# A change to a kernel

A Trainium2 kernel in raw Bass. Each change is traced through the code before it is run; then its result is given, and at the end why.

## The inputs

From the reference program:

~~~python
kernel_name = 'mk_adaln_d2_jaxref_r8_c07ac4'
~~~

The reference program's inputs, by name, type and shape:

~~~text
L0_attn_x: float32 [4, 512, 256]
L0_attn_w0: float32 [2, 128, 128]
L0_attn_w1: float32 [2, 128, 128]
L0_attn_w2: float32 [2, 128, 128]
L0_attn_W_qkv: float32 [256, 768]
L0_attn_W_lr: float32 [256, 6]
L0_attn_b_lr: float32 [6]
L0_attn_W_proj: float32 [256, 256]
L0_attn_onorm_w: float32 [128]
L0_ffn_SU_ug: float32 [256]
L0_ffn_SU_dp: float32 [1024]
L0_ffn_Wscale_ug: float32 [2048]
L0_ffn_Wscale_dp: float32 [256]
L0_ffn_W_up: float32 [1024, 256]
L0_ffn_W_gate: float32 [1024, 256]
L0_ffn_W_down: float32 [256, 1024]
L0_c: float32 [4, 256]
L0_wmod: float32 [256, 1536]
L1_attn_Wqkv: float32 [256, 3136]
L1_attn_Wk_up: float32 [64, 768]
L1_attn_Wv_up: float32 [64, 512]
L1_attn_Wo: float32 [2048, 256]
L1_ffn_switch_w: float32 [8, 65536]
L1_ffn_switch_b: float32 [8]
L1_ffn_w1: float32 [8, 16, 16]
L1_ffn_b1: float32 [8, 16]
L1_ffn_w2: float32 [8, 16, 16]
L1_ffn_b2: float32 [8, 16]
L1_ffn_w3: float32 [256, 256]
L1_ffn_b3: float32 [256]
L1_c: float32 [4, 256]
L1_wmod: float32 [256, 1536]
~~~

## The kernel

This version passes the check below. Parts that the changes do not touch are left out, as marked.

~~~python
from contextlib import ExitStack
import numpy as np
import concourse.bass as bass
from concourse import mybir
ALU = mybir.AluOpType
ACT = mybir.ActivationFunctionType
AX_X = mybir.AxisListType.X
F32 = mybir.dt.float32
BF16 = mybir.dt.bfloat16
P = 128
B, L, D = 4, 512, 256
KT = D // P
HD = 128
H = D // HD
C = 64
NCH = L // C
PAIRS = B // 2
NT = B * L // P
INTER = 1024
MT = INTER // P
LN_EPS = 1e-5
BASE_LR_INV = float(np.log(np.expm1(0.01)))
NH, NKV, LORA, ROPE, NOPE, DV = 16, 4, 64, 64, 128, 128
# ... lines 24 to 34 left out
SHIFT_A, SCALE_A, GATE_A, SHIFT_B, SCALE_B, GATE_B = range(6)
class Beside:
    def sync(self, sp):
        pass
    def tensor(self, pe, n):
        pass
    def scalar(self, act, n):
        pass
    def vector(self, dve, n):
        pass
    def gpsimd(self, pool):
        pass
class Chip:
# ... lines 48 to 65 stand in the diff
    k.ones = k.sbuf("ones", [P, P])
    k.mod = [k.sbuf(f"modT{l}", [P, 6 * KT, B]) for l in range(2)]
# ... lines 68 to 163 stand in the diff
    chunks = k.hT[:].rearrange("p k b l -> p k (b l)").rearrange("p k (t b c) -> p k t b c", t=NCH, b=B)
    with ExitStack() as scope:
        stats = k.sbuf(f"{name}_stats", [P, NT, 6], stack=scope)
        mv = k.sbuf(f"{name}_mv", [P, NT, 2], stack=scope)
        var = k.sbuf(f"{name}_var", [P, NT], stack=scope)
# ... lines 169 to 186 stand in the diff
                        dve.wait_ge(stats_done, NT * before + 4 * g + v + 1)
                        nc.vector.bn_aggr(mv[:, 4 * g + v, :], stats[:, 4 * g + v, :]).then_inc(mv_done, 1)
                    dve.wait_ge(mv_done, NT * before + 4 * g + 4)
                    nc.vector.tensor_scalar(var[:, 4 * g:4 * g + 4], mv[:, 4 * g:4 * g + 4, 1], LN_EPS, None, ALU.add)\
                        .then_inc(var_done, 1)
                sums(0)
                for g, tiles in enumerate(groups):
                    if g + 1 < 4:
                        sums(g + 1)
                    beside.vector(dve, g)
                    dve.wait_ge(rstd_done, 4 * before + g + 1)
                    if g >= 2:
                        dve.wait_ge(turned, 2 * 4 * before + 2 * (g - 1))
                    for v, n in enumerate(tiles):
                        nc.vector.tensor_scalar(xn[:, g % 2, v, :], x_tiles[n], mv[:, 4 * g + v, 0:1], rstd[:, 4 * g + v:4 * g + v + 1],
                                                ALU.subtract, ALU.mult).then_inc(xn_done, 1)
# ... lines 203 to 208 stand in the diff
                        .then_inc(rstd_done, 1)
                beside.gpsimd(pool)
            @block.tensor
# ... lines 212 to 217 stand in the diff
                            pe.wait_ge(taken, 2 * 4 * before + 2 * (g - 2) + kt + 1)
                        for v in range(4):
                            mm = nc.tensor.transpose(bank[2 * (g % 2) + kt][:, P * v:P * v + P],
                                                     xn[:, g % 2, v, P * kt:P * kt + P], k.eye[:])
                        mm.then_inc(turned, 1)
                beside.tensor(pe, 4)
            @block.scalar
            def _(act):
                for g in range(4):
                    beside.scalar(act, g)
                    for kt in range(KT):
                        act.wait_ge(turned, 2 * 4 * before + 2 * g + kt + 1)
# ... lines 230 to 236 stand in the diff
                                if by_chunks:
                                    to = chunks[:, kt, 4 * u:4 * u + 4, b, :]
                                else:
                                    to = k.hT[:, kt, b, 4 * C * u:4 * C * u + 4 * C].rearrange("p (v c) -> p v c", v=4)
                                op = nc.scalar.activation(
                                    to, v[:, :, j, :], ACT.Identity, scale=scale[:, s, b:b + 1], bias=shift[:, h, b:b + 1])
                        else:
                            op = nc.scalar.activation(k.hT[:, kt, g, :], src[:], ACT.Identity,
# ... lines 245 to 307 stand in the diff
    Q = 2 * 3
    W = U * HD
    PH = 10
    G, GT, A, AA, Y, YT, A1, AA1, X2, WN = range(PH)
    ca_b2 = NS_C * NS_A / (NS_B * NS_B)
    MQ = [3 * j + m for m in range(3) for j in range(2)]
# ... lines 314 to 325 stand in the diff
        qkv = sb("qkv", [P, PAIRS, 6, HD])
        sq = sb("qk_square", [P, PAIRS, 4, HD])
        ss_qk, n_qk, r_qk = (sb(n, [P, PAIRS * 4]) for n in ("ss_qk", "n_qk", "r_qk"))
        kl0, kl2, vl1 = (sb(n, [P, PAIRS, H, HD]) for n in ("k_lr0", "k_lr2", "v_lr1"))
        qT, qT_next = sb("qT", [P, PAIRS, H, P]), sb("qT_next", [P, PAIRS, H, P])
        kT, vT = sb("kT", [P, PAIRS, H, P]), sb("vT", [P, PAIRS, H, P])
        s_g, s_u, dgba, dhbm, hid, hb_s, t_1, d_g = (sb(n, [P, PAIRS, H, HD]) for n in (
# ... lines 333 to 335 left out
        w_sq = sb("w_sq", [P, Q, W])
        g_rows, w_rows = (sb(n, [P, Q * U]) for n in ("g_rows", "w_rows"))
        g_ss, g_norm, g_normp = (sb(n, [P, Q * U], BF16) for n in ("g_ss", "g_norm", "g_norm_eps"))
        g_r = sb("g_r", [P, Q * U])
        w_n, w_ne, w_i, w_f = (sb(n, [P, Q * U]) for n in ("w_n", "w_ne", "w_i", "w_f"))
        s_o, h_o = sb("out_sigmoid", [P, U * P]), sb("out_silu", [P, U * P])
        hid_o = sb("out_hidden", [P, PAIRS, H, P])
        o_sq = sb("o_sq", [P, W])
        o_ss, o_ms, o_rt, o_r = (sb(n, [P, U]) for n in ("o_ss", "o_ms", "o_root", "o_r"))
# ... lines 345 to 351 stand in the diff
                 "g_rooted", "g_step", "w_squared", "w_reduced", "w_rooted", "w_step", "w_scaled_dve", "w_scaled_pool",
                 "w_scaled_act", "out_summed", "out_sig", "out_silued", "out_hidden", "o_summed", "o_squared", "o_reduced",
                 "o_mean", "o_rooted", "o_inverted", "o_normed", "o_turned", "oT_taken", "proj_summed", "proj_gated_s", "x_added")
        s = {n: k.sem(f"fw_{n}") for n in names}
        made = [k.sem(f"matrices_made{q}") for q in range(Q)]
        taken = [k.sem(f"matrices_taken{q}") for q in range(Q)]
        scaler = {0: "w_scaled_dve", 1: "w_scaled_pool", 2: "w_scaled_act"}
        def bc(ap, n, f):
            return ap.unsqueeze(2).to_broadcast([P, n, f])
        def flat(x, q):
# ... lines 362 to 391 stand in the diff
                for i in range(PAIRS):
                    for kt in range(KT):
                        mm = nc.tensor.matmul(bank[4 + i][:], h_chunk[:, kt, P * i:P * i + P], w_qkv[:, kt, 0:2 * D],
                                              start=(kt == 0), stop=(kt == KT - 1))
                    mm.then_inc(s["qk_summed"], 1)
            def project_v(c):
# ... lines 398 to 401 left out
                mm.then_inc(s["v_summed"], 1)
# ... lines 403 to 413 left out
            def gates(t, first):
                pe.wait_ge(s["qk_taken"], PAIRS * (t + 1))
                pe.wait_ge(s["v_taken"], t + 1)
                if not first:
                    for q in range(Q):
                        pe.wait_ge(taken[q], PH * t)
# ... lines 420 to 475 left out
            def step(t, first=False, last=False):
                def mats(x, q):
                    return [x[:, q, HD * u:HD * u + HD] for u in range(U)]
                def begin(q, ph):
                    pe.wait_ge(taken[q], PH * t + ph)
                def turn(ph, src):
                    for q in range(Q):
                        begin(q, ph)
                        out = bank[q][:, 0:W // 2].bitcast(BF16)
                        for u in range(U):
                            mm = nc.tensor.transpose(out[:, HD * u:HD * u + HD], mats(src, q)[u], k.eye_bf[:])
                        mm.then_inc(made[q], 1)
# ... lines 488 to 499 left out
                if not last:
# ... lines 501 to 504 left out
                    pe.wait_ge(s["qk_acted"], PAIRS * (t + 2))
# ... lines 506 to 509 left out
                if not last:
                    pe.wait_ge(s["v_acted"], t + 2)
                pe.wait_ge(s["g_reduced"], Q * (t + 1))
                nc.tensor.matmul(bank[7][:, 0:Q * U], k.ones[:], g_rows[:], start=True, stop=True).then_inc(s["g_total"], 1)
# ... lines 514 to 556 left out
        def act_program(act):
# ... lines 558 to 589 left out
            def step(t, first=False, last=False):
                def take(ph, out, scale=1.0, half=False):
                    for q in (MQ if ph == G else range(Q)):
                        act.wait_ge(made[q], PH * t + ph + 1)
                        src = bank[q][:, 0:W // 2].bitcast(BF16) if half else bank[q][:]
# ... lines 595 to 654 left out
        def dve_program(dve):
            def copy_h(c):
                if isinstance(c, int):
                    src = tokens[:, :, B * C * c:B * C * c + B * C]
                else:
                    src = tokens[:, :, bass.ds(c * (B * C), B * C)]
                nc.vector.tensor_copy(h_chunk[:], src).then_inc(s["h_copied"], 1)
# ... lines 662 to 718 left out
                    nc.vector.tensor_tensor(s_u[:, i], gh[:, :, 0, :], s_g[:, i], ALU.mult).then_inc(s["silu_done"], 1)
# ... lines 720 to 728 left out
            def step(t, first=False, last=False):
                def scaled(ph, out, half):
                    for q in range(Q):
                        dve.wait_ge(made[q], PH * t + ph + 1)
                        src = bank[q][:, 0:W // 2].bitcast(BF16) if half else bank[q][:]
# ... lines 734 to 813 left out
        def pool_program(pool):
# ... lines 815 to 835 left out
            def step(t, first=False, last=False):
# ... lines 837 to 869 left out
        for half in range(2):
            for i in range(PAIRS):
                sp.dma_start(k.xb[C * half:C * half + C, 2 * i + j], k.x[C * j:C * j + C, half::2, i, :]).then_inc(k.x_moved, 16)
def stage_ffn(k):
    nc, I, bank = k.nc, k.ins, k.bank
    HALF = INTER // 2
# ... lines 876 to 878 left out
    with ExitStack() as scope:
        def sb(name, shape, dtype=F32):
            return k.sbuf(name, shape, dtype, stack=scope)
# ... lines 882 to 889 left out
        with ExitStack() as prep:
            raw, fly = (k.sbuf(n, [P, 2, KT, INTER], stack=prep) for n in ("ug_raw", "ug_butterfly"))
# ... lines 892 to 898 left out
                def sync(self, sp):
                    for dst, name in loads:
                        sp.dma_start(dst, I[name]).then_inc(f_in, 16)
                    move_to_rows(k, sp)
# ... lines 903 to 957 left out
        silu = sb("ffn_silu", [P, 2, L])
        act_t = sb("ffn_act", [P, MT, L])
        gated = sb("ffn_gated", [P, 2, 2, D])
        with nc.Block() as block:
            @block.sync
            def _(sp):
                sp.sem_inc(act_made, 2)
                sp.sem_inc(down_made, 1)
                sp.sem_inc(added, 1)
                for dst, name in k.attn_loads:
                    sp.dma_start(dst[:], I[name]).then_inc(k.attn_in, 16)
# ... lines 969 to 987 left out
            def _(act):
                with act.Fori(0, B) as b:
                    for m in range(MT):
                        act.wait_ge(ug_made, MT * b + m + 1)
                        nc.scalar.activation(silu[:, m % 2, :], bank[2 * (m % 2) + 1][:], ACT.Silu, scale=ws_gate[:, m:m + 1])\
                            .then_inc(silu_made, 1)
            @block.vector
            def _(dve):
                with dve.Fori(0, B) as b:
# ... lines 997 to 1004 left out
                    gate = k.gates[0][:, bass.ds(b, 1), :].to_broadcast([P, 2, D])
# ... lines 1006 to 1009 left out
            def _(pool):
                pool.wait_ge(k.x_moved, 16 * 8)
                with pool.Fori(0, B) as b:
                    for h in range(2):
                        pool.wait_ge(gated_made, 2 * b + h + 1)
                        tile = k.xb[:, bass.ds(b, 1), 2 * h:2 * h + 2, :].rearrange("p a q d -> p (a q) d")
                        nc.gpsimd.tensor_tensor(tile, tile, gated[:, h], ALU.add).then_inc(added, 1)
# ... lines 1017 to 1021 left out
def stage_attention(k):
    nc, I, bank = k.nc, k.ins, k.bank
# ... lines 1024 to 1027 left out
    with ExitStack() as scope:
        def sb(name, shape, dtype=F32):
            return k.sbuf(name, shape, dtype, stack=scope)
# ... lines 1031 to 1043 left out
            def sync(self, sp):
                for dst, name in loads:
                    sp.dma_start(dst[:], I[name]).then_inc(tables_in, 16)
# ... lines 1047 to 1065 left out
            def scalar(self, act, n):
                for m in shares[n]:
                    act.wait_ge(absorbed, m + 1)
                    if m < 4:
                        op = nc.scalar.activation(w_abs[:, m // 2, 4 * (m % 2):4 * (m % 2) + 4, :].rearrange("p a b -> p (a b)"),
                                                  bank[4 + m % 4][:], ACT.Copy, scale=QK_SCALE)
                    else:
                        op = nc.scalar.activation(w_vo[:, 2 * (m - 4):2 * (m - 4) + 2, :].rearrange("p a b -> p (a b)"),
                                                  bank[4 + m % 4][:], ACT.Copy)
                    op.then_inc(absorbed_taken, 1)
            def vector(self, dve, n):
                if n == 4:
                    dve.wait_ge(tables_in, 16 * len(loads))
                    nc.vector.tensor_copy(mask_bf[:], mask[:])
# ... lines 1080 to 1114 left out
        with nc.Block() as block:
            @block.tensor
            def _(pe):
# ... lines 1118 to 1134 left out
                def turn(b, u):
                    q = units[u][2]
                    pe.wait_ge(s["exped"], NU * b + u + 1)
                    for j in range(q + 1):
                        mm = nc.tensor.transpose(bank[5 + u % 2][:, P * j:P * j + P], probs[:, u % 3, P * j:P * j + P], k.eye[:])
                    mm.then_inc(s["turned"], 1)
# ... lines 1141 to 1217 left out
            def _(act):
# ... lines 1219 to 1222 left out
                def take_rows(b, p):
                    act.wait_ge(s["rows_turned"], NP * b + p + 1)
                    if p == 0 and not first(b):
                        act.wait_ge(s["proj_made"], 2 * b)
                    nc.scalar.activation(oT[:, p, :], bank[0][:], ACT.Copy).then_inc(s["oT_taken"], 1)
# ... lines 1228 to 1236 left out
                def units_of(b):
                    for st in range(NU + LW):
                        p, r = divmod(st, UN)
                        if st < NU:
# ... lines 1241 to 1243 left out
                            nc.scalar.activation(probs[:, st % 3, 0:n], score_bank[st % 3][:, 0:n], ACT.Exp,
                                                 bias=neg_max[:, st % 3:st % 3 + 1], accum_out=den[:, h, q:q + 1]).then_inc(s["exped"], 1)
# ... lines 1246 to 1252 left out
            def _(dve):
# ... lines 1254 to 1258 left out
                def rope_sin(j):
                    to = j ^ 1
# ... lines 1261 to 1309 left out
                def finish(b):
                    gate = k.gates[1][:, bass.ds(b, 1), :].to_broadcast([P, 2, D]) if not isinstance(b, int) \
# ... lines 1312 to 1320 left out
            def _(pool):
# ... lines 1322 to 1347 left out
def stage_experts(k):
    nc, I, bank = k.nc, k.ins, k.bank
    S = P // FH
    BE = B * E
    with ExitStack() as scope:
        def sb(name, shape, dtype=F32):
            return k.sbuf(name, shape, dtype, stack=scope)
# ... lines 1355 to 1361 left out
        before = sb("before", [P, E, E])
        scratch = sb("route_products", [P, KT, ROUTE])
        part = sb("route_parts", [P, BE])
# ... lines 1365 to 1380 left out
        e_in, step, summed, exped = (k.sem(f"moe_{n}") for n in ("in", "step", "route_summed", "route_exped"))
# ... lines 1382 to 1384 left out
        def spread(ap, shape, axis):
            return ap.unsqueeze(axis).to_broadcast(shape)
        ins = [(sw, "switch_w"), (sw_b, "switch_b"), (w12[0], "expert_w1"), (w12[1], "expert_w2"), (b12[0], "expert_b1"),
               (b12[1], "expert_b2"), (w3, "w3"), (b3, "b3"), (blocks, "blocks"), (before, "before")]
        sel = []
        with nc.Block() as block:
            @block.sync
            def _(sp):
                for dst, name in ins:
                    sp.dma_start(dst[:], I[name]).then_inc(e_in, 16)
            @block.vector
            def _(dve):
                n = [0]
                def done(op):
                    n[0] += 1
                    op.then_inc(step, 1)
                    dve.wait_ge(step, n[0])
# ... lines 1402 to 1435 left out
            def _(pe):
                pe.wait_ge(step, BE)
                nc.tensor.matmul(bank[0][:, 0:BE], k.ones[:], part[:], start=True, stop=True).then_inc(summed, 1)
            @block.scalar
            def _(act):
                act.wait_ge(step, BE + 3)
                nc.scalar.activation(prob[:], logit[:], ACT.Exp).then_inc(exped, 1)
            @block.gpsimd
            def _(pool):
                pool.wait_ge(e_in, 16 * len(ins))
                nc.gpsimd.tensor_tensor(xg[:], k.gates[2][:], spread(b3[:], [P, B, D], 1), ALU.mult).then_inc(b3_gated, 1)
                pool.wait_ge(b3_gated, 1)
                for b in range(B):
                    nc.gpsimd.tensor_tensor(k.xb[:, b], k.xb[:, b], spread(xg[:, b], [P, QT, D], 1), ALU.add).then_inc(x_ready, 1)
        items = [(b, kt) for b in range(B) for kt in range(KT)]
        with nc.Block() as block:
            @block.tensor
            def _(pe):
# ... lines 1454 to 1488 left out
            def _(act):
                for n, (b, kt) in enumerate(items):
                    for c in range(2):
                        act.wait_ge(up_made, 2 * n + c + 1)
                        if n >= 1:
                            act.wait_ge(down_made, n)
                        nc.scalar.activation(gel[:, c, :], bank[c][:], ACT.Gelu, bias=bias1[:, c, b:b + 1]).then_inc(gelu_done, 1)
            @block.vector
            def _(dve):
                def out(b):
                    for h in range(2):
                        dve.wait_ge(out_made, 2 * b + h + 1)
                        nc.vector.tensor_tensor(gated[:, b, 2 * h:2 * h + 2, :],
                                                bank[4 + 2 * (b % 2) + h][:].rearrange("p (q d) -> p q d", q=2),
                                                spread(k.gates[2][:, b], [P, 2, D], 1), ALU.mult).then_inc(out_gated, 1)
# ... lines 1504 to 1511 left out
            def _(pool):
                for b in range(B):
                    pool.wait_ge(out_gated, 2 * (b + 1))
                    nc.gpsimd.tensor_tensor(gated[:, b], gated[:, b], k.xb[:, b], ALU.add).then_inc(out_done, 1)
            @block.sync
            def _(sp):
                for b in range(B):
                    sp.wait_ge(out_done, b + 1)
                    sp.dma_start(k.out[b].rearrange("(q p) d -> p q d", p=P), gated[:, b]).then_inc(stored, 16)
                sp.wait_ge(stored, 16 * B)
def build(nc, ins, out):
# ... lines 1523 to 1532 stand in the diff
        stage_attention(k)
        stage_layernorm(k, "ln1b", k.row_tiles, 1, SHIFT_B, by_pairs=False)
        stage_experts(k)
def sylvester(n):
    h = np.ones((1, 1), np.float32)
    while len(h) < n:
        h = np.block([[h, h], [h, -h]])
    return h.astype(np.float32)
def rope_tables():
    inv = (1.0 / 10000.0 ** (np.arange(0, ROPE, 2, dtype=np.float32) / np.float32(ROPE))).astype(np.float32)
    angle = np.outer(np.tile(inv, 2), np.arange(L, dtype=np.float32)).astype(np.float32)
    sign = np.repeat(np.array([-1.0, 1.0], np.float32), ROPE // 2)[:, None]
# ... lines 1545 to 1552 left out
def lay_out(a):
    def rows(w):
        return w.reshape(-1, P, w.shape[1]).transpose(1, 0, 2)
    g = {n: np.asarray(v) for n, v in a.items()}
    ins = {}
# ... lines 1558 to 1602 left out
def kernel(**inputs):
# ... lines 1604 to 1607 left out
    ins = {n: nc.dram_tensor(f"in_{n}", v.shape, mybir.dt.from_np(v.dtype), kind="ExternalInput").ap() for n, v in arrays.items()}
# ... lines 1609 to 1612 left out
~~~

## The check

Each version is built for the chip and then run in the instruction-level simulator with its race detector on. The run must end, and the outputs must be finite and agree with the reference within bounds. A version can fail by a data race, a semaphore race, a deadlock, NaN or inf, wrong values, a read of memory that it has not written, or a refusal by the build. The simulator fills memory that was never written with NaN and refuses most reads of bytes that still belong to an earlier tile. The race detector takes semaphore waits and drains, with what follows from them, as order. Queue order serves between TensorE's matmuls and transposes, except in the row-tile case below; on another engine it does not order a compute instruction's write after an earlier compute instruction's read, whatever the distance. It also counts as data races, when nothing orders them, two engines on one PSUM bank and 32-partition quadrant, reads included; two matmuls from different row tiles of one tiling mode into one bank and quadrant; and two Pool instructions in which different Q7 cores both read or both write the same 16 partitions, the cores being counted from each operand's start partition. A wait on an engine's compute instruction covers its earlier compute instructions. Most reads of SBUF or PSUM bytes last written under another tensor's name are refused, padding included.

## Change 1, to the kernel above

~~~diff
--- before.py
+++ after.py
@@ -48,18 +48,18 @@
     def __init__(self, nc, stack, ins, out):
         self.nc, self.stack, self.ins, self.out = nc, stack, ins, out
         self.norms = 0
-        self.norm_sems = {}
+        self.shared_sems = {}
     def sbuf(self, name, shape, dtype=F32, stack=None):
         return (stack or self.stack).enter_context(self.nc.sbuf_tensor(name, shape, dtype))
-    def norm_sem(self, name):
-        if name not in self.norm_sems:
-            self.norm_sems[name] = self.sem(f"norm_{name}")
-        return self.norm_sems[name]
+    def shared_sem(self, name):
+        if name not in self.shared_sems:
+            self.shared_sems[name] = self.sem(name)
+        return self.shared_sems[name]
     def sem(self, name):
         return self.stack.enter_context(self.nc.semaphore(name))
-def stage_load_and_modulate(k):
-    nc, I = k.nc, k.ins
+def allocate_residents(k):
     k.x = k.sbuf("x_pairs", [P, NCH, PAIRS, D])
+    k.pair_tiles = [k.x[:, n // PAIRS, n % PAIRS, :] for n in range(NT)]
     k.hT = k.sbuf("hT", [P, KT, B, L])
     k.eye = k.sbuf("eye", [P, P])
     k.eye_bf = k.sbuf("eye_bf", [P, P], BF16)
@@ -68,96 +68,92 @@
     k.scale1 = [k.sbuf(f"scale1T{l}", [P, 6 * KT, B]) for l in range(2)]
     k.gate_pairs = k.sbuf("gate_pairs", [P, PAIRS, D])
     k.gates = [k.sbuf(f"gate{g}", [P, B, D]) for g in range(3)]
-    k.half = k.sbuf("half", [P, 32])
-    k.neg_half = k.sbuf("neg_half", [P, 32])
-    with ExitStack() as scope:
-        cT = [k.sbuf(f"cT{l}", [P, KT, B], stack=scope) for l in range(2)]
-        sc = [k.sbuf(f"silu_c{l}", [P, KT, B], stack=scope) for l in range(2)]
-        sc_pairs = k.sbuf("silu_c_pairs", [P, KT, B, C], stack=scope)
-        sc_rows = [k.sbuf(f"silu_c_rows{l}", [P, KT, B, P], stack=scope) for l in range(2)]
-        wmod = [k.sbuf(f"wmod{l}", [P, KT, 6 * D], stack=scope) for l in range(2)]
-        g_raw = k.sbuf("g_raw", [P, 3 * B + PAIRS, D], stack=scope)
-        g_sign = k.sbuf("g_sign", [P, 3 * B + PAIRS, D], stack=scope)
-        x_in, c_in, wmod_in, eye_in = (k.sem(n) for n in ("x_in", "c_in", "wmod_in", "eye_in"))
-        k.x_in = x_in
-        consts_set, silu_done, silu_spread = (k.sem(n) for n in ("consts_set", "silu_done", "silu_spread"))
-        mod_summed, mod_taken, gate_step = (k.sem(n) for n in ("mod_summed", "mod_taken", "gate_step"))
-        gate_summed = k.sem("gate_summed")
-        gate_taken = k.sem("gate_taken")
-        bank = k.bank
-        groups = [(0, GATE_A, None, PAIRS, 0)] + [(l, part, sc_rows[l], B, PAIRS + B * g) for g, (l, part) in
-                                                  enumerate(((0, GATE_B), (1, GATE_A), (1, GATE_B)))]
-        with nc.Block() as block:
-            @block.sync
-            def _(sp):
-                for l in range(2):
-                    sp.dma_start(cT[l][:], I[f"cT{l}"]).then_inc(c_in, 16)
-                for l in range(2):
-                    sp.dma_start(wmod[l][:], I[f"wmod{l}"]).then_inc(wmod_in, 16)
-                sp.dma_start(k.eye[:], I["eye"]).then_inc(eye_in, 16)
-                sp.dma_start(k.x[:], I["x"]).then_inc(x_in, 16)
-            @block.scalar
-            def _(act):
-                act.wait_ge(c_in, 32)
-                for l in range(2):
-                    nc.scalar.activation(sc[l][:], cT[l][:], ACT.Silu).then_inc(silu_done, 1)
-            @block.gpsimd
-            def _(pool):
-                nc.gpsimd.memset(k.ones[:], 1.0).then_inc(consts_set, 1)
-                nc.gpsimd.memset(k.half[:], 0.5).then_inc(consts_set, 1)
-                nc.gpsimd.memset(k.neg_half[:], -0.5).then_inc(consts_set, 1)
-            @block.vector
-            def _(dve):
-                dve.wait_ge(eye_in, 16)
-                nc.vector.tensor_copy(k.eye_bf[:], k.eye[:]).then_inc(consts_set, 1)
-                dve.wait_ge(silu_done, 2)
-                nc.vector.tensor_copy(sc_pairs[:], sc[0][:].unsqueeze(3).to_broadcast([P, KT, B, C])).then_inc(silu_spread, 1)
-                for l in range(2):
-                    nc.vector.tensor_copy(sc_rows[l][:], sc[l][:].unsqueeze(3).to_broadcast([P, KT, B, P])).then_inc(silu_spread, 1)
-                for l in range(2):
-                    dve.wait_ge(mod_summed, l + 1)
-                    src = bank[l][:, 0:6 * KT * B].rearrange("p (m b) -> p m b", b=B)
-                    nc.vector.tensor_copy(k.mod[l][:], src).then_inc(mod_taken, 1)
-                    nc.vector.tensor_scalar(k.scale1[l][:], src, 1.0, None, ALU.add).then_inc(mod_taken, 1)
-                row = 0
-                for g in range(7):
-                    dve.wait_ge(gate_summed, g + 1)
-                    nc.vector.tensor_copy(g_raw[:, row:row + 2, :], bank[(g + 2) % 8][:].rearrange("p (b d) -> p b d", d=D)).then_inc(gate_taken, 1)
-                    row += 2
-                dve.wait_ge(gate_taken, 7)
-                nc.vector.tensor_scalar(g_sign[:], g_raw[:], 0.0, 2.0, ALU.is_ge, ALU.mult).then_inc(gate_step, 1)
-                dve.wait_ge(gate_step, 1)
-                nc.vector.scalar_tensor_tensor(g_raw[:], g_raw[:], -1.0, g_raw[:], ALU.mult, ALU.max).then_inc(gate_step, 1)
-                dve.wait_ge(gate_step, 2)
-                nc.vector.tensor_scalar(g_raw[:], g_raw[:], 0.25, None, ALU.max).then_inc(gate_step, 1)
-                dve.wait_ge(gate_step, 3)
-                nc.vector.scalar_tensor_tensor(k.gate_pairs[:], g_sign[:, 0:PAIRS], -1.0, g_raw[:, 0:PAIRS], ALU.add, ALU.mult)
-                for g in range(3):
-                    r = slice(PAIRS + B * g, PAIRS + B * g + B)
-                    nc.vector.scalar_tensor_tensor(k.gates[g][:], g_sign[:, r], -1.0, g_raw[:, r], ALU.add, ALU.mult)
-            @block.tensor
-            def _(pe):
-                pe.wait_ge(silu_done, 2)
-                pe.wait_ge(wmod_in, 32)
-                for l in range(2):
-                    for m in range(6 * KT):
-                        for kt in range(KT):
-                            mm = nc.tensor.matmul(bank[l][:, B * m:B * m + B], wmod[l][:, kt, P * m:P * m + P],
-                                                  sc[l][:, kt, :], start=(kt == 0), stop=(kt == KT - 1))
-                    mm.then_inc(mod_summed, 1)
-                pe.wait_ge(silu_spread, 3)
-                g = 0
-                for l, part, rows, n, _ in groups:
-                    for b in range(n):
-                        if g == 6:
-                            pe.wait_ge(mod_taken, 2)
-                        for kt in range(KT):
-                            lhs = sc_pairs[:, kt, 2 * b:2 * b + 2, :].rearrange("p j c -> p (j c)") if rows is None else rows[:, kt, b, :]
-                            mm = nc.tensor.matmul(bank[(g + 2) % 8][:, D * (b % 2):D * (b % 2) + D], lhs,
-                                                  wmod[l][:, kt, D * part:D * part + D], start=(kt == 0), stop=(kt == KT - 1))
-                        if b % 2 == 1:
-                            mm.then_inc(gate_summed, 1)
-                            g += 1
+    k.neg_half = k.sbuf("neg_half", [P, 4])
+    k.eye_in, k.x_in, k.consts_set = k.sem("eye_in"), k.sem("x_in"), k.sem("consts_set")
+class Modulation:
+    def __init__(self, k, l, stack, onehot, onehot_pairs):
+        self.k, self.l, self.onehot, self.onehot_pairs = k, l, onehot, onehot_pairs
+        self.cT, self.silu = (k.sbuf(f"{n}{l}", [P, KT, B], stack=stack) for n in ("cT", "silu_c"))
+        self.w = k.sbuf(f"wmod{l}", [P, KT, 6 * D], stack=stack)
+        self.rows = k.sbuf(f"mod_rows{l}", [B, 6 * D], stack=stack)
+        self.sign, self.gate = (k.sbuf(f"{n}{l}", [B, 2, D], stack=stack) for n in ("gate_sign", "gate_rows"))
+        self.w_in = k.sem(f"mod{l}_w_in")
+        self.c_in, self.silu_done, self.rows_made, self.rows_taken, self.turned, self.mod_taken, self.step, self.spread_made, \
+            self.spread_taken = (k.shared_sem(f"mod_{n}") for n in (
+                "c_in", "silu_done", "rows_made", "rows_taken", "turned", "mod_taken", "step", "spread_made", "spread_taken"))
+    def load_c(self, sp):
+        sp.dma_start(self.cT[:], self.k.ins[f"cT{self.l}"]).then_inc(self.c_in, 16)
+    def load_w(self, sp):
+        sp.dma_start(self.w[:], self.k.ins[f"wmod{self.l}"]).then_inc(self.w_in, 16)
+    def take_silu(self, act):
+        act.wait_ge(self.c_in, 32)
+        self.k.nc.scalar.activation(self.silu[:], self.cT[:], ACT.Silu).then_inc(self.silu_done, 1)
+    def make_rows(self, pe):
+        pe.wait_ge(self.silu_done, self.l + 1)
+        pe.wait_ge(self.w_in, 16)
+        for n in range(3):
+            for kt in range(KT):
+                mm = self.k.nc.tensor.matmul(self.k.bank[4 + n][0:B, :], self.silu[:, kt, :], self.w[:, kt, 2 * D * n:2 * D * n + 2 * D],
+                                             start=(kt == 0), stop=(kt == KT - 1))
+            mm.then_inc(self.rows_made, 1)
+    def take_rows(self, act):
+        for n in range(3):
+            act.wait_ge(self.rows_made, 3 * self.l + n + 1)
+            self.k.nc.scalar.activation(self.rows[:, 2 * D * n:2 * D * n + 2 * D], self.k.bank[4 + n][0:B, :], ACT.Copy)\
+                .then_inc(self.rows_taken, 1)
+    def turn(self, pe):
+        pe.wait_ge(self.rows_taken, 3 * self.l + 3)
+        for part in (SHIFT_A, SCALE_A, SHIFT_B, SCALE_B):
+            for m in range(KT * part, KT * part + KT):
+                mm = self.k.nc.tensor.transpose(self.k.bank[7][:, B * m:B * m + B], self.rows[:, P * m:P * m + P], self.k.eye[0:B, 0:B])
+        mm.then_inc(self.turned, 1)
+    def take_mod(self, dve):
+        def parts(x):
+            return x.rearrange("p (a m b) -> p a m b", a=2, b=B)[:, :, 0:2 * KT, :]
+        dve.wait_ge(self.turned, self.l + 1)
+        src = parts(self.k.bank[7][:, 0:6 * KT * B])
+        self.k.nc.vector.tensor_copy(parts(self.k.mod[self.l][:].rearrange("p m b -> p (m b)")), src).then_inc(self.mod_taken, 1)
+        self.k.nc.vector.tensor_scalar(parts(self.k.scale1[self.l][:].rearrange("p m b -> p (m b)")), src, 1.0, None, ALU.add)\
+            .then_inc(self.mod_taken, 1)
+    def guard_gates(self, dve):
+        v, step, gate, sign = self.k.nc.vector, self.step, self.gate[:], self.sign[:]
+        raw = self.rows[:].rearrange("b (a m d) -> b a m d", a=2, d=D)[:, :, GATE_A, :]
+        dve.wait_ge(self.rows_taken, 3 * self.l + 3)
+        v.tensor_scalar(sign, raw, 0.0, 2.0, ALU.is_ge, ALU.mult).then_inc(step, 1)
+        v.scalar_tensor_tensor(gate, raw, -1.0, raw, ALU.mult, ALU.max).then_inc(step, 1)
+        dve.wait_ge(step, 4 * self.l + 2)
+        v.tensor_scalar(gate, gate, 0.25, None, ALU.max).then_inc(step, 1)
+        dve.wait_ge(step, 4 * self.l + 3)
+        v.scalar_tensor_tensor(gate, sign, -1.0, gate, ALU.add, ALU.mult).then_inc(step, 1)
+    def spread(self, pe):
+        k, bank = self.k, self.k.bank
+        pe.wait_ge(self.step, 4 * self.l + 4)
+        pe.wait_ge(self.rows_taken, 3 * self.l + 3)
+        pe.wait_ge(self.mod_taken, 2 * self.l + 2)
+        if self.l == 0:
+            for i in range(PAIRS):
+                mm = k.nc.tensor.matmul(bank[4][:, D * i:D * i + D], self.onehot_pairs[:, i, :], self.gate[:, 0, :], start=True, stop=True)
+            mm.then_inc(self.spread_made, 1)
+            for b in range(B):
+                mm = k.nc.tensor.matmul(bank[5 + b // 2][:, D * (b % 2):D * (b % 2) + D], self.onehot[:, b, :], self.gate[:, 1, :],
+                                        start=True, stop=True)
+                if b % 2 == 1:
+                    mm.then_inc(self.spread_made, 1)
+        else:
+            for b in range(B):
+                k.nc.tensor.matmul(bank[4 + b][:], self.onehot[:, b, :], self.gate[:].rearrange("b a d -> b (a d)"),
+                                   start=True, stop=True).then_inc(self.spread_made, 1)
+    def take_gates(self, act):
+        k, copy = self.k, self.k.nc.scalar.activation
+        for n in range(3 if self.l == 0 else B):
+            act.wait_ge(self.spread_made, 3 * self.l + n + 1)
+            src = k.bank[4 + n][:].rearrange("p (a d) -> p a d", a=2)
+            if self.l == 0:
+                op = copy(k.gate_pairs[:] if n == 0 else k.gates[0][:, 2 * (n - 1):2 * (n - 1) + 2, :], src, ACT.Copy)
+            else:
+                copy(k.gates[1][:, n, :], src[:, 0, :], ACT.Copy)
+                op = copy(k.gates[2][:, n, :], src[:, 1, :], ACT.Copy)
+            op.then_inc(self.spread_taken, 1)
 def stage_layernorm(k, name, x_tiles, layer, part, by_pairs, by_chunks=False, beside=Beside()):
     nc, bank = k.nc, k.bank
     shift, scale = k.mod[layer], k.scale1[layer]
@@ -169,18 +165,18 @@
         rstd = k.sbuf(f"{name}_rstd", [P, NT], stack=scope)
         xn = k.sbuf(f"{name}_xn", [P, 2, 4, D], stack=scope)
         stats_done, mv_done, var_done, rstd_done, xn_done, turned, taken = (
-            k.norm_sem(s) for s in ("stats_done", "mv_done", "var_done", "rstd_done", "xn_done", "turned", "taken"))
+            k.shared_sem(f"norm_{s}") for s in ("stats_done", "mv_done", "var_done", "rstd_done", "xn_done", "turned", "taken"))
         before = k.norms
         k.norms += 1
-        groups = [[(4 * u + v) * PAIRS + i for v in range(4)] for i in range(PAIRS) for u in range(2)] if by_pairs \
+        groups = [[(4 * u + v) * PAIRS + i for v in range(4)] for u in range(2) for i in range(PAIRS)] if by_pairs \
             else [[4 * b + v for v in range(4)] for b in range(B)]
         with nc.Block() as block:
             block.sync(beside.sync)
             @block.vector
             def _(dve):
-                if layer == 0 and part == SHIFT_A:
-                    dve.wait_ge(k.x_in, 16)
                 def sums(g):
+                    if by_chunks and g % 2 == 0:
+                        dve.wait_ge(k.x_in, 16 * (g // 2 + 1))
                     for v, n in enumerate(groups[g]):
                         nc.vector.bn_stats(stats[:, 4 * g + v, :], x_tiles[n]).then_inc(stats_done, 1)
                     for v in range(4):
@@ -203,6 +199,10 @@
                 beside.vector(dve, 4)
             @block.gpsimd
             def _(pool):
+                if by_chunks:
+                    nc.gpsimd.memset(k.neg_half[:], -0.5).then_inc(k.consts_set, 1)
+                    nc.gpsimd.memset(k.ones[:], 1.0).then_inc(k.consts_set, 1)
+                    pool.wait_ge(k.consts_set, 1)
                 for g in range(4):
                     pool.wait_ge(var_done, 4 * before + g + 1)
                     nc.gpsimd.tensor_tensor(rstd[:, 4 * g:4 * g + 4], var[:, 4 * g:4 * g + 4], k.neg_half[:, 0:4], ALU.pow)\
@@ -212,6 +212,8 @@
             def _(pe):
                 for g in range(4):
                     beside.tensor(pe, g)
+                    if by_chunks and g == 0:
+                        pe.wait_ge(k.eye_in, 16)
                     pe.wait_ge(xn_done, NT * before + 4 * g + 4)
                     for kt in range(KT):
                         if g >= 2:
@@ -230,7 +232,7 @@
                         src = bank[2 * (g % 2) + kt]
                         s, h = KT * (part + 1) + kt, KT * part + kt
                         if by_pairs:
-                            i, u = divmod(g, 2)
+                            u, i = divmod(g, 2)
                             v = src[:].rearrange("p (v j c) -> p v j c", v=4, j=2)
                             for j in range(2):
                                 b = 2 * i + j
@@ -245,63 +247,57 @@
                                                       scale=scale[:, s, g:g + 1], bias=shift[:, h, g:g + 1])
                         op.then_inc(taken, 1)
                 beside.scalar(act, 4)
-def stage_learning_rates(k):
-    nc, I, bank = k.nc, k.ins, k.bank
+class LearningRates:
     R = 3 * H
-    k.lr = k.sbuf("lr", [P, NCH, PAIRS, R])
-    with ExitStack() as scope:
-        w = k.sbuf("w_lr", [P, KT, R], stack=scope)
-        bias = k.sbuf("b_lr", [P, R], stack=scope)
-        z, u, v, m = (k.sbuf(f"lr_{n}", [P, NT * R], stack=scope) for n in "zuvm")
-        lr_in, z_summed, step, lr_act = (k.sem(n) for n in ("lr_in", "z_summed", "lr_step", "lr_act"))
-        tokens = k.hT[:].rearrange("p k b l -> p k (b l)")
-        k_lr = k.lr[:].rearrange("p t i r -> p (t i r)")
-        with nc.Block() as block:
-            @block.sync
-            def _(sp):
-                sp.dma_start(w[:], I["w_lr"]).then_inc(lr_in, 16)
-                sp.dma_start(bias[:], I["b_lr"]).then_inc(lr_in, 16)
-            @block.tensor
-            def _(pe):
-                pe.wait_ge(lr_in, 32)
-                for t in range(NCH):
-                    for i in range(PAIRS):
-                        n = t * PAIRS + i
-                        for kt in range(KT):
-                            mm = nc.tensor.matmul(bank[0][:, R * n:R * n + R], tokens[:, kt, P * n:P * n + P],
-                                                  w[:, kt, :], start=(kt == 0), stop=(kt == KT - 1))
-                mm.then_inc(z_summed, 1)
-            @block.vector
-            def _(dve):
-                dve.wait_ge(lr_in, 32)
-                dve.wait_ge(z_summed, 1)
-                n = [0]
-                def done(op):
-                    n[0] += 1
-                    op.then_inc(step, 1)
-                    dve.wait_ge(step, n[0])
-                done(nc.vector.scalar_tensor_tensor(
-                    z[:].rearrange("p (n r) -> p n r", r=R), bank[0][:, 0:NT * R].rearrange("p (n r) -> p n r", r=R),
-                    BASE_LR_INV, bias[:].unsqueeze(1).to_broadcast([P, NT, R]), ALU.add, ALU.add))
-                done(nc.vector.scalar_tensor_tensor(u[:], z[:], -1.0, z[:], ALU.mult, ALU.min))
-                dve.wait_ge(lr_act, 1)
-                done(nc.vector.tensor_scalar(m[:], v[:], 1.0, None, ALU.add))
-                dve.wait_ge(lr_act, 2)
-                done(nc.vector.tensor_scalar(m[:], m[:], -1.0, None, ALU.add))
-                done(nc.vector.tensor_tensor(u[:], u[:], v[:], ALU.mult))
-                done(nc.vector.tensor_scalar(k_lr, m[:], 0.0, None, ALU.is_equal))
-                done(nc.vector.tensor_tensor(v[:], v[:], k_lr, ALU.mult))
-                done(nc.vector.tensor_scalar(m[:], m[:], 1e-30, None, ALU.max))
-                done(nc.vector.reciprocal(m[:], m[:]))
-                done(nc.vector.tensor_tensor(u[:], u[:], m[:], ALU.mult))
-                done(nc.vector.tensor_tensor(u[:], u[:], v[:], ALU.add))
-                done(nc.vector.scalar_tensor_tensor(k_lr, z[:], 0.0, u[:], ALU.max, ALU.add))
-            @block.scalar
-            def _(act):
-                act.wait_ge(step, 2)
-                nc.scalar.activation(v[:], u[:], ACT.Exp).then_inc(lr_act, 1)
-                act.wait_ge(step, 3)
-                nc.scalar.activation(u[:], m[:], ACT.Ln).then_inc(lr_act, 1)
+    def __init__(self, k, stack):
+        self.k = k
+        self.w = k.sbuf("w_lr", [P, KT, self.R], stack=stack)
+        self.bias = k.sbuf("b_lr", [P, self.R], stack=stack)
+        self.z, self.u, self.v, self.m = (k.sbuf(f"lr_{n}", [P, NT * self.R], stack=stack) for n in "zuvm")
+        self.lr_in, self.z_summed, self.step, self.lr_act = (k.sem(n) for n in ("lr_in", "z_summed", "lr_step", "lr_act"))
+    def load(self, sp):
+        sp.dma_start(self.w[:], self.k.ins["w_lr"]).then_inc(self.lr_in, 16)
+        sp.dma_start(self.bias[:], self.k.ins["b_lr"]).then_inc(self.lr_in, 16)
+    def project(self, pe):
+        R, tokens = self.R, self.k.hT[:].rearrange("p k b l -> p k (b l)")
+        pe.wait_ge(self.lr_in, 32)
+        for n in range(NT):
+            for kt in range(KT):
+                mm = self.k.nc.tensor.matmul(self.k.bank[0][:, R * n:R * n + R], tokens[:, kt, P * n:P * n + P],
+                                             self.w[:, kt, :], start=(kt == 0), stop=(kt == KT - 1))
+        mm.then_inc(self.z_summed, 1)
+    def exponentials(self, act):
+        act.wait_ge(self.step, 2)
+        self.k.nc.scalar.activation(self.v[:], self.u[:], ACT.Exp).then_inc(self.lr_act, 1)
+        act.wait_ge(self.step, 3)
+        self.k.nc.scalar.activation(self.u[:], self.m[:], ACT.Ln).then_inc(self.lr_act, 1)
+    def softplus(self, dve):
+        nc, R, step = self.k.nc, self.R, self.step
+        z, u, v, m = (x[:] for x in (self.z, self.u, self.v, self.m))
+        k_lr = self.k.lr[:].rearrange("p t i r -> p (t i r)")
+        dve.wait_ge(self.lr_in, 32)
+        dve.wait_ge(self.z_summed, 1)
+        n = [0]
+        def done(op):
+            n[0] += 1
+            op.then_inc(step, 1)
+            dve.wait_ge(step, n[0])
+        done(nc.vector.scalar_tensor_tensor(
+            z.rearrange("p (n r) -> p n r", r=R), self.k.bank[0][:, 0:NT * R].rearrange("p (n r) -> p n r", r=R),
+            BASE_LR_INV, self.bias[:].unsqueeze(1).to_broadcast([P, NT, R]), ALU.add, ALU.add))
+        done(nc.vector.scalar_tensor_tensor(u, z, -1.0, z, ALU.mult, ALU.min))
+        dve.wait_ge(self.lr_act, 1)
+        done(nc.vector.tensor_scalar(m, v, 1.0, None, ALU.add))
+        dve.wait_ge(self.lr_act, 2)
+        done(nc.vector.tensor_scalar(m, m, -1.0, None, ALU.add))
+        done(nc.vector.tensor_tensor(u, u, v, ALU.mult))
+        done(nc.vector.tensor_scalar(k_lr, m, 0.0, None, ALU.is_equal))
+        done(nc.vector.tensor_tensor(v, v, k_lr, ALU.mult))
+        done(nc.vector.tensor_scalar(m, m, 1e-30, None, ALU.max))
+        done(nc.vector.reciprocal(m, m))
+        done(nc.vector.tensor_tensor(u, u, m, ALU.mult))
+        done(nc.vector.tensor_tensor(u, u, v, ALU.add))
+        done(nc.vector.scalar_tensor_tensor(k_lr, z, 0.0, u, ALU.max, ALU.add))
 def stage_fast_weights(k):
     nc, I, bank = k.nc, k.ins, k.bank
     U = PAIRS * H
@@ -314,12 +310,97 @@
     with ExitStack() as scope:
         def sb(name, shape, dtype=F32):
             return k.sbuf(name, shape, dtype, stack=scope)
+        k.lr = sb("lr", [P, NCH, PAIRS, 3 * H])
         w_qkv = sb("w_qkv", [P, KT, 3 * D])
         w_proj = sb("w_proj", [P, H, D])
         onorm = sb("onorm", [P, 1])
         state = sb("state", [P, Q, U, HD])
         weight = sb("weight", [P, Q, U, HD])
         wnorm = sb("wnorm", [P, Q * U])
+        with ExitStack() as start:
+            onehot = k.sbuf("onehot", [B, B, P], stack=start)
+            onehot_pairs = k.sbuf("onehot_pairs", [B, PAIRS, P], stack=start)
+            mods = [Modulation(k, l, start, onehot, onehot_pairs) for l in range(2)]
+            rates = LearningRates(k, start)
+            n0_sq, n0_rows, n0 = (k.sbuf(n, sh, stack=start) for n, sh in (
+                ("start_square", [P, 3, H, HD]), ("start_sums", [P, 3 * H]), ("start_norms", [P, 3 * H])))
+            w_in, proj_in, onehot_set, start_step = (k.sem(n) for n in ("fw_state_in", "fw_proj_in", "onehot_set", "fw_start_step"))
+            N_STATE = 2 * PAIRS * 2
+            class Start(Beside):
+                def sync(self, sp):
+                    for m in mods:
+                        m.load_c(sp)
+                    sp.dma_start(k.eye[:], I["eye"]).then_inc(k.eye_in, 16)
+                    mods[0].load_w(sp)
+                    for h in range(2):
+                        half = slice(NCH // 2 * h, NCH // 2 * h + NCH // 2)
+                        sp.dma_start(k.x[:, half], I["x"][:, half]).then_inc(k.x_in, 16)
+                    rates.load(sp)
+                    mods[1].load_w(sp)
+                    for i in range(PAIRS):
+                        for j in range(2):
+                            sp.dma_start(state[:, 3 * j:3 * j + 3, H * i:H * i + H, :], I["state0"]).then_inc(w_in, 16)
+                            sp.dma_start(weight[:, 3 * j:3 * j + 3, H * i:H * i + H, :], I["weight0"]).then_inc(w_in, 16)
+                    sp.dma_start(w_proj[:], I["w_proj"]).then_inc(proj_in, 16)
+                    sp.dma_start(onorm[:], I["onorm"]).then_inc(proj_in, 16)
+                    sp.dma_start(w_qkv[:], I["w_qkv"]).then_inc(proj_in, 16)
+                def tensor(self, pe, n):
+                    if n == 0:
+                        mods[0].make_rows(pe)
+                        pe.wait_ge(k.eye_in, 16)
+                        mods[0].turn(pe)
+                    if n == 1:
+                        pe.wait_ge(onehot_set, 2)
+                        mods[0].spread(pe)
+                    if n == 2:
+                        pe.wait_ge(mods[0].spread_taken, 3)
+                        mods[1].make_rows(pe)
+                    if n == 3:
+                        mods[1].turn(pe)
+                    if n == 4:
+                        pe.wait_ge(k.shared_sem("norm_taken"), 2 * 4)
+                        rates.project(pe)
+                        mods[1].spread(pe)
+                def scalar(self, act, n):
+                    if n == 0:
+                        for m in mods:
+                            m.take_silu(act)
+                        mods[0].take_rows(act)
+                        act.wait_ge(mods[0].mod_taken, 2)
+                    if n == 1:
+                        mods[0].take_gates(act)
+                    if n == 3:
+                        mods[1].take_rows(act)
+                    if n == 4:
+                        act.wait_ge(start_step, 2)
+                        nc.scalar.activation(n0[:], n0_rows[:], ACT.Sqrt).then_inc(start_step, 1)
+                        rates.exponentials(act)
+                        mods[1].take_gates(act)
+                def vector(self, dve, n):
+                    if n == 0:
+                        dve.wait_ge(k.eye_in, 16)
+                        nc.vector.tensor_copy(k.eye_bf[:], k.eye[:])
+                        nc.vector.tensor_copy(onehot[:], k.eye[0:B, 0:B].unsqueeze(2).to_broadcast([B, B, P])).then_inc(onehot_set, 1)
+                        nc.vector.tensor_copy(onehot_pairs[:].rearrange("b i (j c) -> b (i j) c", j=2),
+                                              k.eye[0:B, 0:B].unsqueeze(2).to_broadcast([B, B, C])).then_inc(onehot_set, 1)
+                        mods[0].guard_gates(dve)
+                        mods[0].take_mod(dve)
+                    if n == 3:
+                        mods[1].guard_gates(dve)
+                    if n == 4:
+                        mods[1].take_mod(dve)
+                        dve.wait_ge(w_in, 16 * N_STATE)
+                        nc.vector.tensor_tensor(n0_sq[:], state[:, 0:3, 0:H, :], state[:, 0:3, 0:H, :], ALU.mult).then_inc(start_step, 1)
+                        dve.wait_ge(start_step, 1)
+                        nc.vector.tensor_reduce(n0_rows[:], n0_sq[:].rearrange("p m h d -> p (m h) d"), AX_X, ALU.add).then_inc(start_step, 1)
+                        rates.softplus(dve)
+                        dve.wait_ge(start_step, 3)
+                        for j in range(2):
+                            to = wnorm[:, 3 * U * j:3 * U * j + 3 * U].rearrange("p (m i h) -> p m i h", m=3, i=PAIRS)
+                            nc.vector.tensor_copy(to, n0[:].rearrange("p (m h) -> p m h", m=3).unsqueeze(2).to_broadcast([P, 3, PAIRS, H]))
+                        dve.wait_ge(proj_in, 48)
+                        nc.vector.tensor_scalar(w_proj[:], w_proj[:], onorm[:], None, ALU.mult)
+            stage_layernorm(k, "ln0a", k.pair_tiles, 0, SHIFT_A, by_pairs=True, by_chunks=True, beside=Start())
         h_chunk = sb("h_chunk", [P, KT, B * C])
         tokens = k.hT[:].rearrange("p k b l -> p k (b l)")
         sig = sb("qkv_sigmoid", [P, PAIRS, 3 * D])
@@ -345,7 +426,7 @@
         o_n = sb("o_n", [P, PAIRS, H, HD])
         oT = sb("oT", [P, PAIRS, H, P])
         add = sb("proj_gated", [P, PAIRS, D])
-        names = ("w_in", "w_set", "w_rooted0", "h_copied", "qk_summed", "v_summed", "qk_sig", "v_sig", "qk_acted", "v_acted",
+        names = ("h_copied", "qk_summed", "v_summed", "qk_sig", "v_sig", "qk_acted", "v_acted",
                  "qk_squared", "qk_reduced", "qk_rooted", "qk_step", "qk_normed", "lr_applied", "qk_turned", "v_turned",
                  "qk_taken", "v_taken", "q_moved", "gates_summed", "gate_acted", "silu_done", "slope_part", "slope_done",
                  "hidden_done", "dh_used", "grads_ready", "g_squared_dve", "g_squared_pool", "g_reduced", "g_total", "g_copied",
@@ -362,30 +443,6 @@
             return x[:, q].rearrange("p u d -> p (u d)")
         def mat3(ap):
             return ap.rearrange("p (u d) -> p u d", u=U)
-        with nc.Block() as block:
-            @block.sync
-            def _(sp):
-                sp.dma_start(w_qkv[:], I["w_qkv"]).then_inc(s["w_in"], 16)
-                for i in range(PAIRS):
-                    for j in range(2):
-                        for m in range(3):
-                            sp.dma_start(state[:, 3 * j + m, H * i:H * i + H, :], I["state0"][:, m]).then_inc(s["w_in"], 16)
-                            sp.dma_start(weight[:, 3 * j + m, H * i:H * i + H, :], I["weight0"][:, m]).then_inc(s["w_in"], 16)
-                sp.dma_start(w_proj[:], I["w_proj"]).then_inc(s["w_in"], 16)
-                sp.dma_start(onorm[:], I["onorm"]).then_inc(s["w_in"], 16)
-            @block.vector
-            def _(dve):
-                dve.wait_ge(s["w_in"], 16 * 27)
-                for q in range(Q):
-                    nc.vector.tensor_tensor(w_sq[:, q, :], flat(state, q), flat(state, q), ALU.mult).then_inc(s["w_set"], 1)
-                for q in range(Q):
-                    dve.wait_ge(s["w_set"], q + 1)
-                    nc.vector.tensor_reduce(w_rows[:, U * q:U * q + U], mat3(w_sq[:, q]), AX_X, ALU.add).then_inc(s["w_set"], 1)
-                nc.vector.tensor_scalar(w_proj[:], w_proj[:], onorm[:], None, ALU.mult)
-            @block.scalar
-            def _(act):
-                act.wait_ge(s["w_set"], 2 * Q)
-                nc.scalar.activation(wnorm[:], w_rows[:], ACT.Sqrt)
         def pe_program(pe):
             def project_qk(c):
                 pe.wait_ge(s["h_copied"], c + 1)
@@ -1523,10 +1580,7 @@
     with ExitStack() as stack:
         k = Chip(nc, stack, ins, out)
         k.bank = [stack.enter_context(nc.psum_tensor(f"bank{i}", [P, 512], F32)) for i in range(8)]
-        stage_load_and_modulate(k)
-        k.pair_tiles = [k.x[:, n // PAIRS, n % PAIRS, :] for n in range(NT)]
-        stage_layernorm(k, "ln0a", k.pair_tiles, 0, SHIFT_A, by_pairs=True, by_chunks=True)
-        stage_learning_rates(k)
+        allocate_residents(k)
         stage_fast_weights(k)
         stage_ffn(k)
         k.row_tiles = [k.xb[:, n // QT, n % QT, :] for n in range(NT)]
~~~

### Trace

1. The hunks, in the diff's order.
 - `norm_sem` becomes `shared_sem`, keyed by the full name.
 - `allocate_residents` replaces the loading stage. `k.half` goes and `k.neg_half` shrinks to [P,4].
 - `Modulation` uses banks 4 to 7, `rows`, `sign` and `gate`, plus the `mod_*` semaphores.
 - The layernorm takes group order u-outer, new waits on `k.x_in`, Pool memsets of `neg_half` and `ones`, and a PE wait on `eye_in`.
 - `LearningRates` becomes a class using bank 0.
 - `stage_fast_weights` gains a `Start` beside-object that does all loads, modulation, rates and starting norms. `x` is loaded in two halves. The old initial Block is removed.
 - `build` calls `allocate_residents`.

2. Group order. `groups` gives g=0: u=0,i=0, tiles 0,2,4,6; g=1: u=0,i=1, tiles 1,3,5,7; g=2: u=1, tiles 8,10,12,14; g=3: u=1, tiles 9 to 15 odd. The ACT side uses `u, i = divmod(g, 2)`, which agrees. Tile n lies in chunk n//2, so g=0,1 need chunks 0..3 and g=2,3 need chunks 4..7, matching the halves `NCH // 2 * h`.

3. PSUM in `Modulation`. The norm uses `bank[2 * (g % 2) + kt]`, banks 0 to 3, so there is no meeting with banks 4 to 7.
 - l=0 rows fill banks 4,5,6 on partitions 0..3. ACT takes them, `rows_taken`=3, then PE `turn` writes bank 7 columns 0..15 and 24..39.
 - DVE reads exactly m=0..3 of a=0 and a=1, the same columns.
 - `spread` waits for `step` 4, `rows_taken` 3 and `mod_taken` 2 before writing 4,5,6.
 - At n=2 PE waits `spread_taken` 3 before l=1 rows overwrite them. The l=1 `turn` writes bank 7 after `mod_taken` 2, already met in `spread`. The l=1 `spread` waits `rows_taken` 6 and `mod_taken` 4 before banks 4..7.
 
 Each reuse has its wait.

4. Accumulation flags. In bank 4 two matmuls with start and stop set write columns 0..255 and 256..511. By the Trainium skill's page on PSUM, a first matmul clears bits over the bank but not data, and neither group accumulates later, so the first half survives. The rates' groups in bank 0 run one after another (two kt each, R columns), and each is finished before the next opens.

5. Does `rates.project` hit bank 0 while ACT reads it for g=2? It waits `norm_taken` ≥ 8. This is the first norm (`before`=0), and four groups times two kt make 8. Closed.

6. Deadlock, run by hand.
 - DVE: sums(0), sums(1), beside 0: copies of `eye`, `guard_gates` waits `rows_taken` 3.
 - PE n=0: `make_rows` waits `silu_done` 1 and w. ACT n=0 does both Silus after `c_in` 32, then `take_rows`. PE turns, DVE takes, ACT goes on past `mod_taken` 2.
 - PE n=1 spreads after group 0's transposes; ACT n=1 takes the gates.
 - PE n=2 makes rows for l=1; ACT takes them at n=3, after group 2, whose xn DVE wrote before its own beside 3 wait on `rows_taken` 6. PE n=3 `turn` waits the same.
 - n=4: DVE takes mod, squares, reduces (`start_step` 2), ACT Sqrt (3), then DVE softplus with ACT exponentials, then `start_step` 3.
 
 No cycle appears.

7. Same-engine hazards. In `guard_gates` the in-place max waits `4*l+2` and the final op waits `4*l+3`; `step` is incremented by DVE alone, 8 in all. `softplus` waits after each op. `start_step` goes DVE, DVE, ACT, each after a wait on the previous value. `consts_set` is raised by Pool only, `neg_half` first, so waiting for 1 covers it.

8. Values. `raw` picks parts 2 and 5 (a=0,1 with m=2). `gates[0]` gets part 5 of l=0; `gates[1]` and `gates[2]` get parts 2 and 5 of l=1, the old assignment. `wnorm` is written by (m i h) for each j, matching q=3j+m, u=H·i+h. Both initial halves of `state` hold the same matrices, so one norm serves. Use of `k.half` or wider `neg_half` slices in left-out lines cannot be judged.

9. DMA semaphores that are waited at their total: `c_in` 32 for two loads, `lr_in` 32, `w_in` 16·8 with 2·2·2 loads, `proj_in` 48 for three. Each `w_in` of a `Modulation` is its own semaphore, with 16 for one load; `eye_in` likewise. These cannot be met by only part of the loads.

10. `x_in` is different. SP issues
 `sp.dma_start(k.x[:, half], I["x"][:, half]).then_inc(k.x_in, 16)` twice, with no wait between. DVE does
 `dve.wait_ge(k.x_in, 16 * (g // 2 + 1))` under `g % 2 == 0`: 16 at g=0, 32 at g=2. Can the wait for 16 be met by something other than the first half? Both loads are in flight on one queue, each spanning 128 partitions, hence 16 engines giving +1 each. An engine may finish its share of the second half while another still works on the first, so e.g. 10 increments from half 0 and 6 from half 1 make 16.

11. Does queue order on SP close it? The Trainium skill's DMA page says completion is not FIFO per issuing engine. It describes exactly this case: two in-flight DMAs on one semaphore, where a wait for the first one's count can pass early, seen as stale partitions. No other wait on the path of `sums(0)` covers the load: `eye_in` is earlier in the queue and is waited later on DVE. So `bn_stats` of tiles 0,2,4,6 may read bytes of `k.x` not yet landed. The wait of 32 at g=2 is the total and is sound. The version before used one load and one wait of 16.

12. Weighing. Banks, values and the wait chain hold on the printed lines. The one fault is the partial wait on `k.x_in`, met at the first DVE instruction. It exists on every schedule as an ambiguous wait: increments of either unordered DMA can satisfy it. The resulting read of `k.x` is a data race as a consequence, but the cause is the semaphore, so the forecast is that the detector reports a semaphore race on `x_in`.

Verdict before the run: it fails with a semaphore race (chance of passing: 14 in 100).

### Result

The version failed with a semaphore race.

~~~text
SemaphoreRace: DVE (I-75) waits for semaphore $101 x_in >= 16, which can be met by SP (I-56) (incremented it to 16) and also by SP (I-57) (incremented it to 32): on hardware the wait may pass after either.
~~~

## Trying a fix

Step 10 found it: DVE (I-75), waiting for $101 x_in >= 16, can be met by SP (I-56) or SP (I-57), the two half loads of `k.x`. Each half needs its own count. The other printed DMA counts are waited at their totals.

~~~diff
--- before.py
+++ after.py
@@ -70,5 +70,6 @@
     k.gates = [k.sbuf(f"gate{g}", [P, B, D]) for g in range(3)]
     k.neg_half = k.sbuf("neg_half", [P, 4])
-    k.eye_in, k.x_in, k.consts_set = k.sem("eye_in"), k.sem("x_in"), k.sem("consts_set")
+    k.eye_in, k.consts_set = k.sem("eye_in"), k.sem("consts_set")
+    k.x_in = [k.sem(f"x_in{h}") for h in range(2)]
 class Modulation:
     def __init__(self, k, l, stack, onehot, onehot_pairs):
@@ -177,5 +178,5 @@
                 def sums(g):
                     if by_chunks and g % 2 == 0:
-                        dve.wait_ge(k.x_in, 16 * (g // 2 + 1))
+                        dve.wait_ge(k.x_in[g // 2], 16)
                     for v, n in enumerate(groups[g]):
                         nc.vector.bn_stats(stats[:, 4 * g + v, :], x_tiles[n]).then_inc(stats_done, 1)
@@ -335,5 +336,5 @@
                     for h in range(2):
                         half = slice(NCH // 2 * h, NCH // 2 * h + NCH // 2)
-                        sp.dma_start(k.x[:, half], I["x"][:, half]).then_inc(k.x_in, 16)
+                        sp.dma_start(k.x[:, half], I["x"][:, half]).then_inc(k.x_in[h], 16)
                     rates.load(sp)
                     mods[1].load_w(sp)
~~~

Each semaphore now has one load and one wait for its full 16, so neither half can stand in for the other; groups 0 and 1 read only the first half, groups 2 and 3 only the second. The patch takes one more semaphore. A left-out use of `k.x_in`, or a second fault hidden by this early stop, could still fail the run, but the printed waits for banks, rows and gates hold when recounted. Chance of passing: 85 in 100.

The patched version passed the check.

The pass confirms that one semaphore per half removes the race and that nothing hidden behind it fails; the patched version was not run on a chip. It cures the fault: both loads stay in flight and the change keeps its halves, at the price of one more semaphore. "The other printed DMA counts are waited at their totals" says too much: `f_in` and `k.attn_in` have printed loads, but their waits are left out.

## Why change 1 failed

The deciding rule is in the Trainium skill's DMA page: a DMA runs on up to 16 engines that finish independently, and the semaphore counts them, so two DMAs in flight on one semaphore can make up 16 before the first has landed. While both are in flight, only a wait for the full count of both is safe.

Before the change, `k.x` came in one DMA, and 16 was the total. A chip could be harmed by the split as written: the same page reports stale partitions on trn2 from this pattern, so `bn_stats` could read parts of `k.x` that had not landed. That harm was not run here.

The trace in hindsight. The forecast was right. Step 10 decided it, and step 11 rested it on the DMA page's completion rule. Step 12 holds in that the wait stands before DVE's first `bn_stats` and is itself the thing reported. The recounted semaphore totals in step 9 stand: 32, 32, 128, 48. Step 6's "ACT takes them at n=3" agrees with the code. Step 8 left uses of `k.half` and of wider `neg_half` slices in left-out lines open; the patched version restores neither and passes, which settles that. The pass also settles the doubts on bank reuse, deadlock and values in steps 3 to 8 for the simulator.

To carry over. When a load is split into several DMAs that raise one semaphore, check every wait below the total. Such a wait is safe when the increments that it does not count are ordered after the wait, or after the increments that it counts; one issuing queue does not give that order. Otherwise wait for the full count, or give each DMA its own semaphore.
